# A change to a kernel

A Trainium2 kernel in raw Bass. Each change is traced through the code before it is run; then its result is given, and at the end why.

## The inputs

From the reference program:

~~~python
kernel_name = 'mk_decoder_postln_d1_seqx_r8_1d619e'
~~~

The reference program's inputs, by name, type and shape:

~~~text
x: float32 [4, 256, 128]
ctx_1024: float32 [4, 256, 128]
L0_attn_w_qkv: float32 [128, 384]
L0_attn_b_qkv: float32 [384]
L0_attn_w_out: float32 [128, 128]
L0_attn_b_out: float32 [128]
L0_xattn_Wq: float32 [128, 128]
L0_xattn_bq: float32 [128]
L0_xattn_Wk: float32 [128, 128]
L0_xattn_bk: float32 [128]
L0_xattn_Wv: float32 [128, 128]
L0_xattn_bv: float32 [128]
L0_xattn_Wo: float32 [128, 128]
L0_xattn_bo: float32 [128]
L0_ffn_router_w: float32 [16, 128]
L0_ffn_gate_up_w: float32 [16, 128, 256]
L0_ffn_down_w: float32 [16, 128, 128]
L0_ffn_shared_gate_w: float32 [256, 128]
L0_ffn_shared_up_w: float32 [256, 128]
L0_ffn_shared_down_w: float32 [128, 256]
~~~

## The kernel

This version passes the check below. Parts that the changes do not touch are left out, as marked.

~~~python
from contextlib import ExitStack
import numpy as np
import concourse.bass as bass
from concourse import mybir
F32 = mybir.dt.float32
F32R = mybir.dt.float32r
BF16 = mybir.dt.bfloat16
U32 = mybir.dt.uint32
ALU = mybir.AluOpType
ACT = mybir.ActivationFunctionType
AX = mybir.AxisListType
B, S, D, H, HD = 4, 256, 128, 16, 8
WINDOW = 128
HALF = WINDOW // 2
N_TOK = B * S
P = 128
NT = S // P
E, TOP_K, F = 16, 2, 128
NSH = 2
NE = E + NSH
EPS = 1e-5
SCALE = float(HD) ** -0.5
BAND = P + HALF
MASKED = -1e30
NJ = 2 * B
NPART = 3
ZERO0, NM0 = 64, 96
KS_ROWS, KT_ROWS = 96, 99
AHEAD = 23
VW = 32
CH = 512
NC = N_TOK // CH
PT_RING, W_RING = 8, 6
DOWN_LAG = 3
H_RING = DOWN_LAG + 1
GU_CH = 2 * 2 * F
MOE0 = NJ * H
LAST = MOE0 + NC * NE + 8
BQ, BK, BV, XQ, XQS, XK, XKS, XV = range(8)
WQ, WQS, WK, WKS, WV, WO = range(6)
def is_local(j):
    return j < B
def tasks_at(n):
    out = []
    for j in range(NJ):
        at = {"q": -40, "q_hi": -39, "q_mid": -38, "v": -29, "stack": -31} if is_local(j) else \
             {"v": -29, "q": -34, "q_hi": -33, "q_mid": -31, "stack": -30}
        at.update({"neg_max": H - AHEAD, "nm_turn": H - AHEAD + 3, "o_even": 10, "o_odd": 18,
                   "norm0": 20, "norm1": 22, "o_turn": 24, "proj": 26, "ln": 27, "y_turn": 29})
        if not is_local(j):
            first = 5 * (j - B) - 37 - H * j
            at.update({"k": first, "k_hi": first + 1, "k_mid": first + 3, "route": 31, "gates": 33, "w_turn": 36})
        if j == NJ - 1:
            at.update({"norm0": 19, "norm1": 20, "o_turn": 21, "proj": 22, "ln": 22, "y_turn": 23, "route": 24,
                       "gates": 24, "w_turn": 25})
        out += [(name, j) for name, d in at.items() if n == H * j + d]
    return out
STEPS = range(-48, LAST)
A_TASKS = [t for n in STEPS for t in tasks_at(n) if t[0] in ("q", "k", "v", "nm_turn")]
K_ORDER = [j for n in STEPS for name, j in tasks_at(n) if name == ("q" if is_local(j) else "k")]
E_TASKS = [t for n in STEPS for t in tasks_at(n) if t[0] in ("norm0", "norm1", "o_turn", "proj", "y_turn", "route",
                                                             "w_turn")]
def expert_order(i):
    return (E + i) if i < NSH else i - NSH
def decoder_layer(nc, t, scratch_parts, scratch_w, out):
    ctx = ExitStack()
    with ctx:
        def sb(name, shape, dt=F32):
            return ctx.enter_context(nc.sbuf_tensor(name, shape, dt))
        def sem(name):
            return ctx.enter_context(nc.semaphore(name))
        def bank(name):
            return ctx.enter_context(nc.psum_tensor(name, [P, 512], F32))
        xT, ctxT = sb("xT", [P, N_TOK]), sb("ctxT", [P, N_TOK])
        x_tok = sb("x_tok", [P, B * NT, D])
        w_attn = sb("w_attn", [P, 4, D])
        w_cross = sb("w_cross", [P, 6, D])
        bias = sb("bias", [P, 8])
        out_bias = sb("out_bias", [P, 2, D])
        cos_t, sin_t = sb("cos_t", [P, S]), sb("sin_t", [P, S])
        ident = sb("ident", [P, P])
        ident_b = sb("ident_b", [P, P], BF16)
        band = sb("band", [P, NT * BAND], BF16)
        iota = sb("iota", [P, E])
        w_router = sb("w_router", [P, E])
        w_gu = sb("w_gu", [P, 2, GU_CH])
        w_gu_hi = sb("w_gu_hi", [P, NE * 2 * F], F32R)
        w_gu_lo = sb("w_gu_lo", [P, NE * 2 * F], F32R)
        w_down = sb("w_down", [P, NE, D])
        half_neg = sb("half_neg", [P, NT])
        full = [sb("q_full", [P, S]), sb("k_full", [P, S])]
        rope = [sb("q_rope", [P, 2, S]), sb("k_rope", [P, 2, S])]
        rest = [sb("q_rest", [P, S]), sb("k_rest", [P, S])]
        parts = [sb("q_parts", [P, NPART, S], BF16), sb("k_parts", [P, NPART, S], BF16)]
        q_stack = [sb(f"q_stack{i}", [P, H, S], BF16) for i in range(3)]
        k_stack = [sb(f"k_stack{i}", [P, H, S], BF16) for i in range(3)]
        v_ones = [sb(f"v_ones{i}", [P, NT, H, VW]) for i in range(3)]
        row_max = [sb(f"row_max{i}", [P, NT, H]) for i in range(2)]
        nm_rest = sb("nm_rest", [P, 2, NT, H])
        nm = sb("nm", [P, NT, NPART, H], BF16)
        nm_t = sb("nm_t", [NPART * H, S], BF16)
        probs = sb("probs", [P, PT_RING, NT * S])
        oT = sb("oT", [P, 4, S])
        denom = sb("denom", [P, H])
        o_tok = sb("o_tok", [P, NT, D])
        oT_n = sb("oT_n", [P, S])
        z = sb("z", [P, NT, D])
        stats, mean_var = sb("stats", [P, NT, 6]), sb("mean_var", [P, NT, 2])
        var_eps, rstd = sb("var_eps", [P, NT]), sb("rstd", [P, NT])
        y1, y1_res = sb("y1", [P, B * NT, D]), sb("y1_res", [P, B * NT, D])
        y1T = sb("y1T", [P, N_TOK])
        y2 = sb("y2", [P, B * NT, D])
        y2T = sb("y2T", [P, N_TOK])
        y2T_hi, y2T_lo = sb("y2T_hi", [P, N_TOK], F32R), sb("y2T_lo", [P, N_TOK], F32R)
        logits = sb("logits", [P, NT, E])
        top, top_at = sb("top", [P, NT, 8]), sb("top_at", [P, NT, 8], U32)
        top_f = sb("top_f", [P, NT, 8])
        gate_e, gate_s = sb("gate_e", [P, NT, TOP_K]), sb("gate_s", [P, NT, TOP_K])
        pick = sb("pick", [P, NT, E])
        w_full = sb("w_full", [P, NT, E])
        wT = sb("wT", [E, S])
        w_bc = probs[:, 0:W_RING, :]
        spare = q_stack[0][:, :, :].rearrange("p h s -> p (h s)").bitcast(F32).rearrange("p (a b c) -> p a b c",
                                                                                          a=2, b=2)
        silu, h_raw = spare[:, 0], spare[:, 1]
        h_w = sb("h_w", [P, H_RING, CH])
        spare = k_stack[0][:, 0:8, :].rearrange("p h s -> p (h s)").bitcast(F32).rearrange("p (a n d) -> p a n d",
                                                                                          a=2, d=D)
        z3, y3 = spare[:, 0], spare[:, 1]
        stats3, mean_var3 = sb("stats3", [P, 4, 6]), sb("mean_var3", [P, 4, 2])
        var_eps3, rstd3 = sb("var_eps3", [P, 4]), sb("rstd3", [P, 4])
        half_neg3 = sb("half_neg3", [P, 4])
        ps_s = [bank("ps_s0"), bank("ps_s1")]
        ps_t = [bank("ps_t0"), bank("ps_t1")]
        ps_o = [bank("ps_o0"), bank("ps_o1")]
        ps_a, ps_e = bank("ps_a"), bank("ps_e")
        ld_first, ld_cross, ld_tok = sem("ld_first"), sem("ld_cross"), sem("ld_tok")
        masks_ready = sem("masks_ready")
        ld_gu, ld_down = [sem("ld_gu0"), sem("ld_gu1")], sem("ld_down")
        rows_zero = [sem(f"rows_zero{i}") for i in range(3)]
        ones_fixed, cols_fixed = sem("ones_fixed"), sem("cols_fixed")
        res_ready = sem("res_ready")
        a_filled, e_filled = sem("a_filled"), sem("e_filled")
        roped = [sem("q_roped"), sem("k_roped")]
        full_ready = [sem("q_full_ready"), sem("k_full_ready")]
        hi_ready = [sem("q_hi"), sem("k_hi")]
        rest_ready = [sem("q_rest_ready"), sem("k_rest_ready")]
        mid_ready = [sem("q_mid_ready"), sem("k_mid_ready")]
        lo_ready = [sem("q_lo"), sem("k_lo")]
        scr_written = [sem("q_scr"), sem("k_scr")]
        stacked = [[sem(f"{x}_stacked{i}") for i in range(3)] for x in "qk"]
        v_ready = sem("v_ready")
        s_scored, max_ready = sem("s_scored"), sem("max_ready")
        nm_ready, nm_turned = sem("nm_ready"), sem("nm_turned")
        nm_stacked = [sem(f"nm_stacked{i}") for i in range(2)]
        t_scored, exp_done = sem("t_scored"), sem("exp_done")
        pv_done, o_out = sem("pv_done"), sem("o_out")
        o_norm, o_turned, z_ready = sem("o_norm"), sem("o_turned"), sem("z_ready")
        var_ready, rstd_ready, y_ready = sem("var_ready"), sem("rstd_ready"), sem("y_ready")
        yT_ready, y2_split = sem("yT_ready"), sem("y2_split")
        y1_res_ready = sem("y1_res_ready")
        logits_ready = sem("logits_ready")
        top_ready, gate_exp, w_ready, wT_ready = sem("top_ready"), sem("gate_exp"), sem("w_ready"), sem("wT_ready")
        w_scr = sem("w_scr")
        w_bc_ready = [sem(f"w_bc_ready{i}") for i in range(W_RING)]
        gu_split = sem("gu_split")
        gu_done, silu_done, h_ready, down_done = sem("gu_done"), sem("silu_done"), sem("h_ready"), sem("down_done")
        var3_ready, rstd3_ready, y3_ready = sem("var3_ready"), sem("rstd3_ready"), sem("y3_ready")
        stored = sem("stored")
        dve_step = sem("dve_step")
        pool_step = sem("pool_step")
        def tok(b):
            return slice(b * S, (b + 1) * S)
        def a_turn(name, j):
            return A_TASKS.index((name, j))
        def e_turn(name, j):
            return E_TASKS.index((name, j))
        def turn_of(side, j):
            return K_ORDER.index(j) if side else j
        def q_cols(j, kt):
            return (HALF * kt, BAND) if is_local(j) else (0, S)
        def routed(m):
            return (m // NE) * E + max(0, m % NE - NSH)
        def zero_rows(stack):
            return stack[ZERO0:96, :, :].bitcast(U32)
        block = ctx.enter_context(nc.Block())
        @block.sync
        def _(sp):
            sp.dma_start(w_attn[:, 0:2], t["w_attn"][:, 0:2]).then_inc(ld_first, 16)
            sp.dma_start(xT[:, tok(0)], t["xT"][:, tok(0)]).then_inc(ld_first, 16)
            sp.dma_start(bias[:], t["bias"]).then_inc(ld_first, 16)
            sp.dma_start(w_attn[:, 2:4], t["w_attn"][:, 2:4]).then_inc(ld_tok, 16)
            sp.dma_start(xT[:, S:N_TOK], t["xT"][:, S:N_TOK]).then_inc(ld_tok, 16)
            sp.dma_start(w_cross[:], t["w_cross"]).then_inc(ld_cross, 16)
            sp.dma_start(ctxT[:], t["ctxT"]).then_inc(ld_cross, 16)
            sp.dma_start(cos_t[:], t["cos"]).then_inc(ld_cross, 16)
            sp.dma_start(sin_t[:], t["sin"]).then_inc(ld_cross, 16)
            sp.dma_start(x_tok[:], t["x"].rearrange("(n p) d -> p n d", p=P)).then_inc(ld_tok, 16)
            sp.dma_start(out_bias[:], t["out_bias"].partition_broadcast(P)).then_inc(ld_tok, 16)
            def write_parts(side, j):
                sp.wait_ge(lo_ready[side], turn_of(side, j) + 1)
                sp.wait_ge(mid_ready[side], turn_of(side, j) + 1)
                sp.dma_start(scratch_parts[j, side].rearrange("a p t -> p a t"),
                             parts[side][:, :, :]).then_inc(scr_written[side], 16)
            def read_stack(side, j):
                if j >= 3:
                    sp.wait_ge(t_scored, H * (j - 2))
                else:
                    sp.wait_ge(rows_zero[j], 1)
                sp.wait_ge(scr_written[side], 16 * (turn_of(side, j) + 1))
                src = scratch_parts[j, side].rearrange("a (d h) t -> a d (h t)", d=HD)
                dst = (q_stack, k_stack)[side][j % 3][0:NPART * NPART * HD].rearrange("p h t -> p (h t)")
                if side == 0:
                    sp.dma_start(dst, src.rearrange("a d n -> (a d) n").partition_broadcast(NPART)
                                 ).then_inc(stacked[side][j % 3], 16)
                else:
                    for b in range(NPART):
                        rows = NPART * HD
                        sp.dma_start(dst[rows * b:rows * (b + 1)], src[b].partition_broadcast(NPART)
                                     ).then_inc(stacked[side][j % 3], 16)
            for n in STEPS:
                for name, j in tasks_at(n):
                    if name == "q_mid":
                        write_parts(0, j)
                        if is_local(j):
                            write_parts(1, j)
                    if name == "k_mid":
                        write_parts(1, j)
                    if name == "stack":
                        read_stack(1, j)
                        read_stack(0, j)
                    if name == "stack" and j == 0:
                        sp.dma_start(w_down[:], t["w_down"]).then_inc(ld_down, 16)
                        sp.dma_start(w_router[:], t["w_router"]).then_inc(ld_down, 16)
                        sp.dma_start(iota[:], t["iota"]).then_inc(ld_down, 16)
                if n % 8 == 2 and 0 <= n // 8 < NE // 2:
                    k = n // 8
                    if k >= 2:
                        sp.wait_ge(gu_split, 2 * (k - 1))
                    sp.dma_start(w_gu[:, k % 2, :], t["w_gu"][:, k * GU_CH:(k + 1) * GU_CH]).then_inc(ld_gu[k % 2], 16)
                if n == MOE0:
                    sp.wait_ge(pv_done, 4 * NJ)
                if n >= MOE0:
                    for m in (range(4) if n == MOE0 else [n - MOE0 + 3]):
                        if m >= NC * NE or m % NE < NSH:
                            continue
                        r = routed(m)
                        c = m // NE
                        sp.wait_ge(w_scr, 16 * 2 * (c + 1))
                        if r >= W_RING:
                            prev = r - W_RING
                            sp.wait_ge(h_ready, (prev // E) * NE + prev % E + NSH + 1)
                        sp.dma_start(w_bc[:, r % W_RING, :],
                                     scratch_w[expert_order(m % NE), c * CH:(c + 1) * CH].partition_broadcast(P)
                                     ).then_inc(w_bc_ready[r % W_RING], 16)
                    for c in range(NC):
                        if n == MOE0 + NE * (c + 1) + DOWN_LAG + 4:
                            sp.wait_ge(y3_ready, c + 1)
                            sp.dma_start(out[c * CH:(c + 1) * CH, :].rearrange("(n p) d -> p n d", p=P),
                                         y3[:]).then_inc(stored, 16)
            sp.wait_ge(stored, 16 * NC)
        @block.tensor
        def _(pe):
            def first_scores(j, i):
                unit = H * j + i
                qt, pair = i // 8, i % 8
                k0, width = q_cols(j, qt)
                dst = ps_s[unit % 2]
                if i == 0:
                    pe.wait_ge(stacked[0][j % 3], 16 * (j // 3 + 1))
                    pe.wait_ge(stacked[1][j % 3], 16 * NPART * (j // 3 + 1))
                if unit >= 2:
                    pe.wait_ge(max_ready, unit - 1)
                if is_local(j):
                    if unit == 0:
                        pe.wait_ge(masks_ready, 3)
                    pe.matmul(dst[:, 0:2 * width],
                              ident_b[:, :],
                              band[:, qt * BAND:(qt + 1) * BAND].unsqueeze(1).to_broadcast([P, 2, BAND]),
                              start=True, stop=False, skip_group_check=True)
                for k in range(2):
                    h = 2 * pair + k
                    last = pe.matmul(dst[:, k * width:(k + 1) * width],
                                     q_stack[j % 3][0:KS_ROWS, h, qt * P:(qt + 1) * P],
                                     k_stack[j % 3][0:KS_ROWS, h, k0:k0 + width],
                                     start=not is_local(j), stop=True, skip_group_check=True)
                last.then_inc(s_scored, 1)
            def second_scores(j, h):
                unit = H * j + h
                dst = ps_t[unit % 2]
                if h == 0:
                    pe.wait_ge(nm_stacked[j % 2], 16 * (j // 2 + 1))
                    if j < 3:
                        pe.wait_ge(ones_fixed, j + 1)
                if unit >= 2:
                    pe.wait_ge(exp_done, unit - 1)
                width = q_cols(j, 0)[1]
                if is_local(j):
                    pe.matmul(dst[:, 0:NT * width], ident_b[:, :], band[:, :], start=True, stop=False,
                              skip_group_check=True)
                for kt in range(NT):
                    q0 = q_cols(j, kt)[0]
                    last = pe.matmul(dst[:, kt * width:(kt + 1) * width],
                                     k_stack[j % 3][0:KT_ROWS, h, kt * P:(kt + 1) * P],
                                     q_stack[j % 3][0:KT_ROWS, h, q0:q0 + width],
                                     start=not is_local(j), stop=True, skip_group_check=True)
                last.then_inc(t_scored, 1)
            def weigh_values(j, g):
                pe.wait_ge(exp_done, H * j + 4 * g + 4)
                if g == 0:
                    pe.wait_ge(v_ready, j + 1)
                if g % 2 == 0 and j >= 1:
                    pe.wait_ge(o_out, 2 * (j - 1) + g // 2 + 1)
                for kt in range(NT):
                    q0, width = q_cols(j, kt)
                    for c in range(4):
                        h = 4 * g + c
                        col = (g % 2) * S + q0
                        last = pe.matmul(ps_o[g // 2][32 * c:32 * c + VW, col:col + width],
                                         v_ones[j % 3][:, kt, h, :],
                                         probs[:, (H * j + h) % PT_RING, kt * width:(kt + 1) * width],
                                         start=(kt == 0), stop=(kt == NT - 1), skip_group_check=True)
                last.then_inc(pv_done, 1)
            def turn_a(name, j):
                k = a_turn(name, j)
                if k:
                    last, i = A_TASKS[k - 1]
                    if last == "q" and is_local(i):
                        pe.wait_ge(full_ready[1], turn_of(1, i) + 1)
                    elif last == "q":
                        pe.wait_ge(roped[0], i - B + 1)
                    elif last == "k":
                        pe.wait_ge(roped[1], i - B + 1)
                    elif last == "v":
                        pe.wait_ge(v_ready, i + 1)
                    else:
                        pe.wait_ge(nm_turned, i + 1)
            def turn_e(name, j):
                k = e_turn(name, j)
                if k:
                    last, i = E_TASKS[k - 1]
                    if last in ("norm0", "norm1"):
                        pe.wait_ge(o_norm, 2 * i + int(last[-1]) + 1)
                    elif last == "o_turn":
                        pe.wait_ge(o_turned, i + 1)
                    elif last == "proj":
                        pe.wait_ge(z_ready, i + 1)
                    elif last == "y_turn" and is_local(i):
                        pe.wait_ge(yT_ready, i + 1)
                    elif last == "y_turn":
                        pe.wait_ge(y2_split, i - B + 1)
                    elif last == "route":
                        pe.wait_ge(logits_ready, i - B + 1)
                    else:
                        pe.wait_ge(wT_ready, i - B + 1)
            def task(name, j):
                b = j % B
                if name in ("q", "k"):
                    turn_a(name, j)
                    if is_local(j):
                        if j == 0:
                            pe.wait_ge(ld_first, 48)
                        if j == 1:
                            pe.wait_ge(ld_tok, 64)
                        pairs = [(w_attn[:, 0, :], xT), (w_attn[:, 1, :], xT)]
                    elif name == "q":
                        pe.wait_ge(yT_ready, b + 1)
                        pairs = [(w_cross[:, WQ, :], y1T), (w_cross[:, WQS, :], y1T)]
                    else:
                        pe.wait_ge(ld_cross, 64)
                        pairs = [(w_cross[:, WK, :], ctxT), (w_cross[:, WKS, :], ctxT)]
                    for k, (w, src) in enumerate(pairs):
                        last = pe.matmul(ps_a[:, k * S:(k + 1) * S], w, src[:, tok(b)], start=True, stop=True)
                    last.then_inc(a_filled, 1)
                elif name == "v":
                    turn_a(name, j)
                    src, w = (xT, w_attn[:, 2, :]) if is_local(j) else (ctxT, w_cross[:, WV, :])
                    for kt in range(NT):
                        at = b * S + kt * P
                        last = pe.matmul(ps_a[:, kt * D:(kt + 1) * D], src[:, at:at + P], w, start=True, stop=True)
                    last.then_inc(a_filled, 1)
                elif name == "nm_turn":
                    turn_a(name, j)
                    pe.wait_ge(nm_ready, j + 1)
                    for qt in range(NT):
                        last = pe.transpose(ps_a[0:NPART * H, :].bitcast(BF16)[:, qt * P:(qt + 1) * P],
                                            nm[:, qt].rearrange("p a h -> p (a h)"), ident_b[:, :])
                    last.then_inc(a_filled, 1)
                elif name in ("norm0", "norm1"):
                    turn_e(name, j)
                    qt = int(name[-1])
                    pe.wait_ge(o_out, 2 * j + 2)
                    for g in range(4):
                        last = pe.transpose(ps_e[:, g * P:(g + 1) * P], oT[:, g, qt * P:(qt + 1) * P], ident[:, :])
                    last.then_inc(e_filled, 1)
                elif name == "o_turn":
                    turn_e(name, j)
                    for qt in range(NT):
                        last = pe.transpose(ps_e[:, qt * P:(qt + 1) * P], o_tok[:, qt, :], ident[:, :])
                    last.then_inc(e_filled, 1)
                elif name == "proj":
                    turn_e(name, j)
                    w = w_attn[:, 3, :] if is_local(j) else w_cross[:, WO, :]
                    for qt in range(NT):
                        last = pe.matmul(ps_e[:, qt * D:(qt + 1) * D], oT_n[:, qt * P:(qt + 1) * P], w,
                                         start=True, stop=True)
                    last.then_inc(e_filled, 1)
                elif name == "y_turn":
                    turn_e(name, j)
                    pe.wait_ge(y_ready, j + 1)
                    y = y1 if is_local(j) else y2
                    for qt in range(NT):
                        last = pe.transpose(ps_e[:, qt * P:(qt + 1) * P], y[:, b * NT + qt, :], ident[:, :])
                    last.then_inc(e_filled, 1)
                elif name == "route":
                    turn_e(name, j)
                    pe.wait_ge(yT_ready, j + 1)
                    if j == B:
                        pe.wait_ge(ld_down, 48)
                    for qt in range(NT):
                        at = b * S + qt * P
                        last = pe.matmul(ps_e[:, qt * E:(qt + 1) * E], y2T[:, at:at + P], w_router[:, :],
                                         start=True, stop=True)
                    last.then_inc(e_filled, 1)
                elif name == "w_turn":
                    turn_e(name, j)
                    pe.wait_ge(w_ready, b + 1)
                    for qt in range(NT):
                        last = pe.transpose(ps_e[0:E, qt * P:(qt + 1) * P], w_full[:, qt, :], ident[:, :])
                    last.then_inc(e_filled, 1)
            def gate_up(m):
                c, e = m // NE, expert_order(m % NE)
                banks = (ps_s[m % 2], ps_t[m % 2])
                if m == 0:
                    pe.wait_ge(gu_split, 2 * NE // 2)
                    pe.wait_ge(max_ready, NJ * H)
                    pe.wait_ge(exp_done, NJ * H)
                if m % NE == 0:
                    pe.wait_ge(y2_split, 2 * (c + 1))
                if m >= 2:
                    pe.wait_ge(h_ready, m - 1)
                for k, dst in enumerate(banks):
# ... lines 443 to 447 left out
            def down(m):
                c, e = m // NE, expert_order(m % NE)
                pe.wait_ge(h_ready, m + 1)
                if m == 0:
                    pe.wait_ge(ld_down, 48)
                if m % NE == 0:
                    pe.wait_ge(o_out, 2 * NJ)
                for k in range(CH // P):
                    last = pe.matmul(ps_o[c][:, k * D:(k + 1) * D], h_w[:, m % H_RING, k * P:(k + 1) * P], w_down[:, e, :],
                                     start=(m % NE == 0 and k == 0), stop=(m % NE == NE - 1),
                                     skip_group_check=True)
                last.then_inc(down_done, 1)
# ... lines 460 to 475 left out
        def _(dve):
            chain = [0]
            def link(ins):
                chain[0] += 1
                ins.then_inc(dve_step, 1)
                dve.wait_ge(dve_step, chain[0])
# ... lines 482 to 485 left out
            def maxima(j, i):
                unit = H * j + i
                qt, pair = i // 8, i % 8
                width = q_cols(j, 0)[1]
                dve.wait_ge(s_scored, unit + 1)
                if i == 0 and j >= 2:
                    dve.wait_ge(nm_ready, j - 1)
                dve.tensor_reduce(row_max[j % 2][:, qt, 2 * pair:2 * pair + 2],
                                  ps_s[unit % 2][:, 0:2 * width].rearrange("p (k w) -> p k w", k=2),
                                  AX.X, ALU.max).then_inc(max_ready, 1)
            def rope_side(side, j):
                b0 = (XQ, XK)[side]
                if side == 1:
                    dve.wait_ge(a_filled, a_turn("k", j) + 1)
                else:
                    dve.wait_ge(a_filled, a_turn("q", j) + 1)
                if j > B:
                    dve.wait_ge(full_ready[side], turn_of(side, j - 1) + 1)
                if j == B:
                    dve.wait_ge(ld_cross, 64)
                dve.scalar_tensor_tensor(rope[side][:, 0, :], ps_a[:, 0:S], bias[:, b0:b0 + 1], cos_t[:, :],
                                         ALU.add, ALU.mult)
                dve.scalar_tensor_tensor(rope[side][:, 1, :], ps_a[:, S:2 * S], bias[:, b0 + 1:b0 + 2], sin_t[:, :],
                                         ALU.add, ALU.mult).then_inc(roped[side], 1)
            def layer_norm_stats(src, st, mv, ve, tiles, ready):
                for k in range(tiles):
                    last = dve.bn_stats(st[:, k, :], src[:, k, :])
                link(last)
                for k in range(tiles):
                    last = dve.bn_aggr(mv[:, k, :], st[:, k, :])
                link(last)
                dve.tensor_scalar(ve[:, :], mv[:, :, 1], EPS, None, ALU.add).then_inc(ready, 1)
            def task(name, j):
# ... lines 519 to 542 left out
                if name == "proj":
                    dve.wait_ge(e_filled, e_turn(name, j) + 1)
                    if is_local(j):
                        dve.wait_ge(res_ready, 1)
                        res = x_tok
                    else:
                        dve.wait_ge(y1_res_ready, b + 1)
                        res = y1_res
# ... lines 551 to 555 left out
                if name == "ln":
                    dve.wait_ge(rstd_ready, j + 1)
                    y = y1 if is_local(j) else y2
                    for k in range(NT):
                        last = dve.tensor_scalar(y[:, b * NT + k, :], z[:, k, :], mean_var[:, k, 0:1],
# ... lines 561 to 563 left out
                if name == "y_turn" and not is_local(j):
                    dve.wait_ge(yT_ready, j + 1)
                    dve.tensor_tensor(y2T_lo[:, tok(b)], ps_e[:, 0:S], y2T_hi[:, tok(b)].bitcast(F32),
                                      ALU.subtract).then_inc(y2_split, 1)
                if name == "route":
                    dve.wait_ge(e_filled, e_turn(name, j) + 1)
                    ins = dve.tensor_copy(logits[:, :, :].rearrange("p n e -> p (n e)"), ps_e[:, 0:NT * E])
# ... lines 571 to 579 left out
                    link(dve.tensor_copy(top_f[:, :, :], top_at[:, :, :]))
                if name == "gates":
                    dve.wait_ge(gate_exp, b + 1)
                    link(dve.tensor_scalar(gate_s[:, :, :], gate_e[:, :, :], 1.0, None, ALU.add))
# ... lines 584 to 588 left out
                    if b >= 1:
                        dve.wait_ge(e_filled, e_turn("w_turn", j - 1) + 1)
                    for k in range(NT):
                        last = dve.tensor_scalar(w_full[:, k, :], iota[:, :], top_f[:, k, 1:2], gate_s[:, k, 1:2],
# ... lines 593 to 595 left out
            def hidden(m):
                c, e = m // NE, expert_order(m % NE)
                dve.wait_ge(silu_done, m + 1)
                if m >= H_RING:
                    dve.wait_ge(down_done, m - H_RING + 1)
                dst = h_raw[:, m % 2, :] if e < E else h_w[:, m % H_RING, :]
                ins = dve.tensor_tensor(dst, silu[:, m % 2, :], ps_t[m % 2][:, :], ALU.mult)
                if e < E:
# ... lines 604 to 608 left out
            def last_norm_stats(c):
                dve.wait_ge(down_done, NE * (c + 1))
                if c:
                    dve.wait_ge(y3_ready, c)
                link(dve.tensor_tensor(z3[:, :, :].rearrange("p n d -> p (n d)"), ps_o[c][:, :],
                                       y2[:, 4 * c:4 * c + 4, :].rearrange("p n d -> p (n d)"), ALU.add))
                layer_norm_stats(z3, stats3, mean_var3, var_eps3, 4, var3_ready)
            def last_norm(c):
                dve.wait_ge(rstd3_ready, c + 1)
                if c:
                    dve.wait_ge(stored, 16 * c)
                for k in range(4):
                    last = dve.tensor_scalar(y3[:, k, :], z3[:, k, :], mean_var3[:, k, 0:1], rstd3[:, k:k + 1],
                                             ALU.subtract, ALU.mult)
                last.then_inc(y3_ready, 1)
# ... lines 624 to 637 left out
        def _(act):
            def exponentials(j, h):
                unit = H * j + h
                width = NT * q_cols(j, 0)[1]
                act.wait_ge(t_scored, unit + 1)
                if unit >= PT_RING:
                    act.wait_ge(pv_done, (unit - PT_RING) // 4 + 1)
                act.activation(probs[:, unit % PT_RING, 0:width], ps_t[unit % 2][:, 0:width], ACT.Exp,
                               scale=SCALE).then_inc(exp_done, 1)
            def hi_part(side, j):
                k = turn_of(side, j)
                act.wait_ge(full_ready[side], k + 1)
                if k:
                    act.wait_ge(scr_written[side], 16 * k)
                act.activation(parts[side][:, 0, :], full[side][:, :], ACT.Copy).then_inc(hi_ready[side], 1)
            def mid_part(side, j):
                act.wait_ge(rest_ready[side], turn_of(side, j) + 1)
                act.activation(parts[side][:, 1, :], rest[side][:, :], ACT.Copy).then_inc(mid_ready[side], 1)
            def task(name, j):
# ... lines 657 to 665 left out
                if name == "q_hi":
                    for side in ((0, 1) if is_local(j) else (0,)):
                        hi_part(side, j)
                if name == "k_hi":
                    hi_part(1, j)
                if name == "q_mid":
                    for side in ((0, 1) if is_local(j) else (0,)):
                        mid_part(side, j)
                if name == "k_mid":
                    mid_part(1, j)
                if name == "v":
                    act.wait_ge(a_filled, a_turn(name, j) + 1)
                    if j < 3:
                        act.wait_ge(cols_fixed, j + 1)
                    else:
                        act.wait_ge(pv_done, 4 * (j - 2))
                    act.activation(v_ones[j % 3][:, :, :, 0:HD],
# ... lines 683 to 701 left out
                if name == "o_turn":
                    act.wait_ge(e_filled, e_turn(name, j) + 1)
                    col = BV if is_local(j) else XV
                    act.activation(oT_n[:, :], ps_e[:, 0:S], ACT.Identity,
                                   bias=bias[:, col:col + 1]).then_inc(o_turned, 1)
                if name == "y_turn":
                    act.wait_ge(e_filled, e_turn(name, j) + 1)
                    if is_local(j):
                        act.activation(y1T[:, tok(b)], ps_e[:, 0:S], ACT.Copy).then_inc(yT_ready, 1)
                    else:
                        act.activation(y2T[:, tok(b)], ps_e[:, 0:S], ACT.Copy)
                        act.activation(y2T_hi[:, tok(b)], ps_e[:, 0:S], ACT.Copy).then_inc(yT_ready, 1)
                if name == "route":
                    act.wait_ge(top_ready, b + 1)
                    act.activation(gate_e[:, :, :], top[:, :, 0:TOP_K], ACT.Exp, scale=-1.0).then_inc(gate_exp, 1)
                if name == "w_turn":
                    act.wait_ge(e_filled, e_turn(name, j) + 1)
                    if b:
# ... lines 720 to 723 left out
            def gate(m):
                act.wait_ge(gu_done, m + 1)
                if m == 0:
                    act.wait_ge(t_scored, NJ * H)
                if m >= 2:
                    act.wait_ge(h_ready, m - 1)
                act.activation(silu[:, m % 2, :], ps_s[m % 2][:, :], ACT.Silu).then_inc(silu_done, 1)
            for n in STEPS:
                if n in (-28, -22):
                    i = 1 if n == -28 else 2
                    act.memzero(zero_rows(q_stack[i]))
                    act.memzero(zero_rows(k_stack[i])).then_inc(rows_zero[i], 1)
# ... lines 736 to 742 left out
        def _(pool):
# ... lines 744 to 754 left out
            pool.wait_ge(pool_step, 5)
            for k in range(NT):
                cols = band[:, k * BAND:(k + 1) * BAND]
                last = pool.affine_select(out=cols, in_=cols, compare_op=ALU.is_ge, fill=MASKED,
                                          base=HALF * (1 - k), pattern=[[1, BAND]], channel_multiplier=-1)
            last.then_inc(masks_ready, 1)
            pool.memset(half_neg[:], -0.5)
            pool.memset(half_neg3[:], -0.5).then_inc(pool_step, 1)
            for i in range(3):
                pool.memset(v_ones[i][:, :, :, HD + 1:VW], 0.0)
                pool.memset(v_ones[i][:, :, :, HD:HD + 1], 1.0).then_inc(cols_fixed, 1)
            def split(side, j):
                k = turn_of(side, j)
                pool.wait_ge(hi_ready[side], k + 1)
                if k:
                    pool.wait_ge(lo_ready[side], k)
                    pool.wait_ge(mid_ready[side], k)
                pool.tensor_tensor(rest[side][:, :], full[side][:, :], parts[side][:, 0, :],
                                   ALU.subtract).then_inc(rest_ready[side], 1)
            def lo_part(side, j):
                pool.wait_ge(mid_ready[side], turn_of(side, j) + 1)
                pool.wait_ge(rest_ready[side], turn_of(side, j) + 1)
                pool.tensor_tensor(parts[side][:, 2, :], rest[side][:, :], parts[side][:, 1, :],
                                   ALU.subtract).then_inc(lo_ready[side], 1)
            def sum_rope(side, j):
                pool.wait_ge(roped[side], j - B + 1)
                pool.wait_ge(rest_ready[side], turn_of(side, j))
                pool.tensor_tensor(full[side][:, :], rope[side][:, 0, :], rope[side][:, 1, :],
                                   ALU.add).then_inc(full_ready[side], 1)
            def task(name, j):
                b = j % B
                if name == "q" and not is_local(j):
                    sum_rope(0, j)
                if name == "k":
                    sum_rope(1, j)
                if name == "q_hi":
                    for side in ((0, 1) if is_local(j) else (0,)):
                        split(side, j)
                if name == "k_hi":
                    split(1, j)
                if name == "q_mid":
                    for side in ((0, 1) if is_local(j) else (0,)):
                        lo_part(side, j)
                if name == "k_mid":
                    lo_part(1, j)
                if name == "proj":
                    pool.wait_ge(var_ready, j + 1)
                    if j:
                        pool.wait_ge(y_ready, j)
                    pool.tensor_tensor(rstd[:, :], var_eps[:, :], half_neg[:, :], ALU.pow).then_inc(rstd_ready, 1)
                if name == "y_turn" and is_local(j):
                    pool.wait_ge(y_ready, j + 1)
                    pool.tensor_tensor(y1_res[:, b * NT:(b + 1) * NT, :], y1[:, b * NT:(b + 1) * NT, :],
                                       out_bias[:, 1, :].unsqueeze(1).to_broadcast([P, NT, D]),
                                       ALU.add).then_inc(y1_res_ready, 1)
            def split_weights(k):
                cols = slice(k * GU_CH, (k + 1) * GU_CH)
                pool.wait_ge(ld_gu[k % 2], 16 * (k // 2 + 1))
                pool.tensor_scalar(w_gu_hi[:, cols], w_gu[:, k % 2, :], 1.0, 0.0, ALU.mult,
                                   ALU.add).then_inc(gu_split, 1)
                pool.wait_ge(gu_split, 2 * k + 1)
                pool.tensor_tensor(w_gu_lo[:, cols], w_gu[:, k % 2, :], w_gu_hi[:, cols].bitcast(F32),
                                   ALU.subtract).then_inc(gu_split, 1)
            for n in STEPS:
                if n == -20:
                    pool.wait_ge(ld_tok, 64)
                    pool.tensor_tensor(x_tok[:, :, :], x_tok[:, :, :],
                                       out_bias[:, 0, :].unsqueeze(1).to_broadcast([P, B * NT, D]),
                                       ALU.add).then_inc(res_ready, 1)
                    pool.wait_ge(pool_step, 6)
                for name, j in tasks_at(n):
                    task(name, j)
                if n >= 4 and n % 8 == 4 and n // 8 < NE // 2:
                    split_weights(n // 8)
                for c in range(NC):
                    if n == MOE0 + NE * (c + 1) + DOWN_LAG:
                        pool.wait_ge(var3_ready, c + 1)
                        if c:
                            pool.wait_ge(y3_ready, c)
                        pool.tensor_tensor(rstd3[:, :], var_eps3[:, :], half_neg3[:, :],
                                           ALU.pow).then_inc(rstd3_ready, 1)
def _layouts(inp):
    c = np.ascontiguousarray
    def by_dim(w):
        return w.reshape(w.shape[:-1] + (H, HD)).swapaxes(-1, -2).reshape(w.shape)
    def swap_halves(w):
        s = w.shape
        return by_dim(w.reshape(s[:-1] + (H, 2, HD // 2))[..., ::-1, :].reshape(s))
    x = inp["x"].reshape(N_TOK, D)
    wq, wk, wv, wo = (inp[f"L0_xattn_W{n}"].T for n in "qkvo")
    bq, bk, bv = (inp[f"L0_xattn_b{n}"] for n in "qkv")
    bqkv = inp["L0_attn_b_qkv"]
    wqkv = inp["L0_attn_w_qkv"].reshape(D, 3, D)
    gu = np.concatenate([
        inp["L0_ffn_gate_up_w"].transpose(1, 0, 2).reshape(D, E * 2 * F),
        np.stack([inp["L0_ffn_shared_gate_w"].reshape(NSH, F, D), inp["L0_ffn_shared_up_w"].reshape(NSH, F, D)],
                 axis=1).transpose(3, 0, 1, 2).reshape(D, NSH * 2 * F)], axis=1)
    down = np.concatenate([
        inp["L0_ffn_down_w"].transpose(1, 0, 2),
        inp["L0_ffn_shared_down_w"].T.reshape(NSH, F, D).transpose(1, 0, 2)], axis=1)
    return {
        "x": c(x), "xT": c(x.T), "ctxT": c(inp["ctx_1024"].reshape(N_TOK, D).T),
        "w_attn": c(np.stack([by_dim(wqkv[:, 0]), by_dim(wqkv[:, 1]), wqkv[:, 2], inp["L0_attn_w_out"]], axis=1)),
        "w_cross": c(np.stack([by_dim(wq), swap_halves(wq), by_dim(wk), swap_halves(wk), wv, wo], axis=1)),
        "bias": c(np.stack([by_dim(bqkv[0:D]), by_dim(bqkv[D:2 * D]), bqkv[2 * D:], by_dim(bq), swap_halves(bq),
                            by_dim(bk), swap_halves(bk), bv], axis=1)),
        "out_bias": c(np.stack([inp["L0_attn_b_out"], inp["L0_xattn_bo"]])),
        "w_router": c(inp["L0_ffn_router_w"].T), "w_gu": c(gu), "w_down": c(down),
    }
def _tables():
    inv_freq = (1.0 / 10000.0 ** (np.arange(0, HD, 2, dtype=np.float32) / np.float32(HD))).astype(np.float32)
    angle = np.arange(S, dtype=np.float32)[None, :] * inv_freq[:, None]
    cos, sin = np.cos(angle).astype(np.float32), np.sin(angle).astype(np.float32)
    return {
        "cos": np.repeat(np.concatenate([cos, cos]), H, axis=0),
        "sin": np.repeat(np.concatenate([-sin, sin]), H, axis=0),
        "iota": np.tile(np.arange(E, dtype=np.float32), (P, 1)),
    }
def kernel(**inputs):
    import concourse.bacc as _bacc
    from concourse import mybir as _mybir
    from concourse.bass_utils import run_bass_kernel_spmd as _run
    arrays = {**_layouts({k: np.asarray(v) for k, v in inputs.items()}), **_tables()}
    nc = _bacc.Bacc("TRN2", target_bir_lowering=False, num_devices=1)
    t = {n: nc.dram_tensor(n + "_dram", a.shape, _mybir.dt.from_np(a.dtype), kind="ExternalInput").ap()
         for n, a in arrays.items()}
    scratch_parts = nc.dram_tensor("scratch_parts", [NJ, 2, NPART, P, S], _mybir.dt.bfloat16).ap()
    scratch_w = nc.dram_tensor("scratch_w", [E, N_TOK], _mybir.dt.float32).ap()
    out = nc.dram_tensor("out_dram", [N_TOK, D], _mybir.dt.float32, kind="ExternalOutput").ap()
    decoder_layer(nc, t, scratch_parts, scratch_w, out)
    r = _run(nc, [{n + "_dram": a for n, a in arrays.items()}], core_ids=[0])
    return r.results[0]["out_dram"].reshape(B, S, D)
~~~

## The check

Each version is built for the chip and then run in the instruction-level simulator with its race detector on. The run must end, and the outputs must be finite and agree with the reference within bounds. A version can fail by a data race, a semaphore race, a deadlock, NaN or inf, wrong values, a read of memory that it has not written, or a refusal by the build. The simulator fills memory that was never written with NaN and refuses most reads of bytes that still belong to an earlier tile. The race detector takes semaphore waits and drains, with what follows from them, as order. Queue order serves between TensorE's matmuls and transposes, except in the row-tile case below; on another engine it does not order a compute instruction's write after an earlier compute instruction's read, whatever the distance. It also counts as data races, when nothing orders them, two engines on one PSUM bank and 32-partition quadrant, reads included; two matmuls from different row tiles of one tiling mode into one bank and quadrant; and two Pool instructions in which different Q7 cores both read or both write the same 16 partitions, the cores being counted from each operand's start partition. A wait on an engine's compute instruction covers its earlier compute instructions. Most reads of SBUF or PSUM bytes last written under another tensor's name are refused, padding included.

## Change 1, to the kernel above

~~~diff
--- before.py
+++ after.py
@@ -48,8 +48,7 @@
         at.update({"neg_max": H - AHEAD, "nm_turn": H - AHEAD + 3, "o_even": 10, "o_odd": 18,
                    "norm0": 20, "norm1": 22, "o_turn": 24, "proj": 26, "ln": 27, "y_turn": 29})
         if not is_local(j):
-            first = 5 * (j - B) - 37 - H * j
-            at.update({"k": first, "k_hi": first + 1, "k_mid": first + 3, "route": 31, "gates": 33, "w_turn": 36})
+            at.update({"k": -48, "k_hi": -46, "k_mid": -44, "route": 31, "gates": 33, "w_turn": 36})
         if j == NJ - 1:
             at.update({"norm0": 19, "norm1": 20, "o_turn": 21, "proj": 22, "ln": 22, "y_turn": 23, "route": 24,
                        "gates": 24, "w_turn": 25})
@@ -134,7 +133,7 @@
         ps_t = [bank("ps_t0"), bank("ps_t1")]
         ps_o = [bank("ps_o0"), bank("ps_o1")]
         ps_a, ps_e = bank("ps_a"), bank("ps_e")
-        ld_first, ld_cross, ld_tok = sem("ld_first"), sem("ld_cross"), sem("ld_tok")
+        ld_first, ld_v, ld_cross, ld_tok = sem("ld_first"), sem("ld_v"), sem("ld_cross"), sem("ld_tok")
         masks_ready = sem("masks_ready")
         ld_gu, ld_down = [sem("ld_gu0"), sem("ld_gu1")], sem("ld_down")
         rows_zero = [sem(f"rows_zero{i}") for i in range(3)]
@@ -189,12 +188,8 @@
             sp.dma_start(w_attn[:, 0:2], t["w_attn"][:, 0:2]).then_inc(ld_first, 16)
             sp.dma_start(xT[:, tok(0)], t["xT"][:, tok(0)]).then_inc(ld_first, 16)
             sp.dma_start(bias[:], t["bias"]).then_inc(ld_first, 16)
-            sp.dma_start(w_attn[:, 2:4], t["w_attn"][:, 2:4]).then_inc(ld_tok, 16)
+            sp.dma_start(w_attn[:, 2:4], t["w_attn"][:, 2:4]).then_inc(ld_v, 16)
             sp.dma_start(xT[:, S:N_TOK], t["xT"][:, S:N_TOK]).then_inc(ld_tok, 16)
-            sp.dma_start(w_cross[:], t["w_cross"]).then_inc(ld_cross, 16)
-            sp.dma_start(ctxT[:], t["ctxT"]).then_inc(ld_cross, 16)
-            sp.dma_start(cos_t[:], t["cos"]).then_inc(ld_cross, 16)
-            sp.dma_start(sin_t[:], t["sin"]).then_inc(ld_cross, 16)
             sp.dma_start(x_tok[:], t["x"].rearrange("(n p) d -> p n d", p=P)).then_inc(ld_tok, 16)
             sp.dma_start(out_bias[:], t["out_bias"].partition_broadcast(P)).then_inc(ld_tok, 16)
             def write_parts(side, j):
@@ -230,6 +225,10 @@
                         read_stack(1, j)
                         read_stack(0, j)
                     if name == "stack" and j == 0:
+                        sp.dma_start(w_cross[:], t["w_cross"]).then_inc(ld_cross, 16)
+                        sp.dma_start(ctxT[:], t["ctxT"]).then_inc(ld_cross, 16)
+                        sp.dma_start(cos_t[:], t["cos"]).then_inc(ld_cross, 16)
+                        sp.dma_start(sin_t[:], t["sin"]).then_inc(ld_cross, 16)
                         sp.dma_start(w_down[:], t["w_down"]).then_inc(ld_down, 16)
                         sp.dma_start(w_router[:], t["w_router"]).then_inc(ld_down, 16)
                         sp.dma_start(iota[:], t["iota"]).then_inc(ld_down, 16)
@@ -361,7 +360,7 @@
                         if j == 0:
                             pe.wait_ge(ld_first, 48)
                         if j == 1:
-                            pe.wait_ge(ld_tok, 64)
+                            pe.wait_ge(ld_tok, 48)
                         pairs = [(w_attn[:, 0, :], xT), (w_attn[:, 1, :], xT)]
                     elif name == "q":
                         pe.wait_ge(yT_ready, b + 1)
@@ -374,6 +373,8 @@
                     last.then_inc(a_filled, 1)
                 elif name == "v":
                     turn_a(name, j)
+                    if j == 0:
+                        pe.wait_ge(ld_v, 16)
                     src, w = (xT, w_attn[:, 2, :]) if is_local(j) else (ctxT, w_cross[:, WV, :])
                     for kt in range(NT):
                         at = b * S + kt * P
@@ -817,7 +818,7 @@
                                    ALU.subtract).then_inc(gu_split, 1)
             for n in STEPS:
                 if n == -20:
-                    pool.wait_ge(ld_tok, 64)
+                    pool.wait_ge(ld_tok, 48)
                     pool.tensor_tensor(x_tok[:, :, :], x_tok[:, :, :],
                                        out_bias[:, 0, :].unsqueeze(1).to_broadcast([P, B * NT, D]),
                                        ALU.add).then_inc(res_ready, 1)
~~~

### Trace

1. Hunks in order.
 - `tasks_at`: cross `k`, `k_hi`, `k_mid` move to offsets -48, -46, -44. This alters `A_TASKS`, `K_ORDER`, `a_turn` and `turn_of(1, j)`, hence the targets on `a_filled`, `full_ready[1]`, `hi_ready[1]`, `rest_ready[1]`, `mid_ready[1]`, `lo_ready[1]` and `scr_written[1]`.
 - New semaphore `ld_v`.
 - `w_attn[:, 2:4]` load signals `ld_v`; four `ld_cross` loads leave the preamble.
 - The same four loads reappear at `stack` of j=0.
 - PE wait at q of j=1: `ld_tok` 64 becomes 48.
 - PE `v` of j=0 waits `ld_v` 16.
 - Pool wait at n=-20: `ld_tok` 64 becomes 48.

2. Task steps. Cross `k` falls at n = 16j-48: 16, 32, 48, 64 for j=4..7. `k_hi` falls at 18, 34, 50, 66 and `k_mid` at 20, 36, 52, 68. All lie inside `STEPS`, so none is dropped. Local `q` is at -40, -24, -8, 8, so `K_ORDER` is 0,1,2,3,4,5,6,7 and `turn_of(1, j)` equals j. Every j occurs once.

3. Is K ready before its use? `read_stack(1, j)` for cross j runs at 16j-30: 34 for j=4, 82 for j=7. Its scratch write comes at 20 and 68. On SP the write precedes the read, and `sp.wait_ge(scr_written[side], 16 * (turn_of(side, j) + 1))` asks for 80 at j=4, met by the writes of turns 0..4. SP makes those writes at -38, -22, -6, 10, 20, which is turn order. The DRAM dependence is closed by a full count.

4. `ps_a` handover. Around the first moved task the sequence is q3 (8), nm_turn1 (12), k4 (16), v3 (19), nm_turn2 (28), q4 (30), k5 (32), v4 (35). No two of these share a step: residues mod 16 are 8 for local q, 14 for cross q, 0 for k, 3 for v, 12 for nm_turn. At k4 PE waits `nm_turned` 2. At v3 it waits `roped[1]` 1. At k5 it waits `roped[0]` 1. At k7 (64) the previous task is q6 (62), so it waits `roped[0]` 3. At the start, v0 (-29) now follows q0 directly and waits `full_ready[1]` 1, the same form that k4 used after q0 before. The lines that fill `full` for local j are left out. That wait form is unchanged, so no new consumer appears.

5. Rope buffers. For k4 DVE waits `a_filled` and, at `j == B`, `ld_cross` 64. For k5 it also waits `full_ready[1]` at `turn_of(1, 4) + 1` = 5, so Pool has summed k4 out of `rope[1]`. For k7 the value is 7. Can a local increment stand in for a cross one? All four local turns come first. `sum_rope(1, 4)` waits `rest_ready[1]` 4, which follows all local `full` contents having been made and read, so increments 1..4 precede the fifth. No wait can be met by the wrong increment.

6. The single-buffered `full[1]`, `rest[1]`, `parts[1]`. Trip j=4, k=4: Pool's sum at 16 waits `roped[1]` 1 and `rest_ready[1]` 4 (split of j=3 at step 9). ACT `hi_part` at 18 waits `full_ready[1]` 5 and `scr_written[1]` 64 (the j=3 write, SP step 10), so overwriting part 0 follows its DMA read. `split` waits `hi_ready[1]` 5, `lo_ready[1]` 4, `mid_ready[1]` 4. `mid_part` and `lo_part` stand behind `rest_ready[1]` 5 and thus behind the same DMA wait. Trip j=7: targets are `rest_ready` 7, `scr_written` 112, `full_ready` 8, all one step behind their producers. The write-after-read hazards each have a semaphore.

7. Could SP stall the chain? At n=17 `read_stack(1, 3)` waits `t_scored` 16. At 18 the weight load k=2 waits `gu_split` 2, from Pool step 4. At 20 `write_parts(1, 4)` waits `lo_ready[1]` 5 and `mid_ready[1]` 5. Which later event would units 0..15 need? They need, among others, stacks of j=0 (issued at -31), `exp_done` and the maxima; none of these depends on SP step 17 or on k4. At 34, `t_scored` 32 needs j=1 only. Then `k_hi` of j=5 at ACT step 34 needs `scr_written[1]` 80, which SP issued at 20, ahead of that wait. The exact steps of the score units are in left-out lines. From `AHEAD` and the printed offsets, unit n appears to belong near step n, and then no cycle closes.

8. Pool and PE at the moved steps. Pool's sum at 16 waits on DVE's rope of step 16, which waits on PE's k4, which waits on `nm_turned` 2 and `ld_cross`. None needs a later Pool instruction. Pool at 20 runs `lo_part` before `split_weights(2)`, so the weight wait does not stand ahead of the K part. At 36 `lo_part(1, 5)` again precedes `split_weights(4)`.

9. The moved loads. `w_cross`, `ctxT`, `cos_t`, `sin_t` are issued at n=-31, after `read_stack` of j=0. That stack waits `rows_zero[0]` and `scr_written` 16 on each side, both from local work that needs only `ld_first`. First readers: PE k4 at 16 with `pe.wait_ge(ld_cross, 64)`; cross q at 30 and v4 at 35 follow on PE; DVE's `cos_t` and `sin_t` at k4 follow its own 64. Four loads times 16 is 64, a full total.

10. `ld_tok` now has three loads: xT rest, `x_tok`, `out_bias`, making 48. Both printed waits say 48. A leftover 64 would hang; none is printed. The PE wait at -24 precedes the first use of `xT` beyond `tok(0)` (q1 itself; v1 is at -13). Pool at -20 covers `x_tok` and `out_bias`.

11. Does removing the early `ld_cross` wait strip cover from another reader? v0 at -29 reads `w_attn[:, 2, :]` before q1's wait at -24, and formerly followed k4, whose `ld_cross` wait stood between. That is exactly the exposed place. `if j == 0: pe.wait_ge(ld_v, 16)` runs before v0's matmuls, so the bytes have landed. Slot 3 is read by `proj` at 26, later on PE. Slots 0 and 1, `xT[:, tok(0)]` and `bias` are behind `ld_first` 48, which ACT and DVE inherit through `a_filled`. Identity and mask tiles have their own `masks_ready` wait.

12. Legality: no operand or engine changes, no memory grows, and one semaphore is added to roughly a hundred where 256 exist.

13. Weighing: order, counts and first readers all close on printed lines. The riskiest access is v0's read of `w_attn[:, 2, :]`, closed by the new `ld_v` wait; next is the K parts reuse, closed by `scr_written` 16k. Residual doubt lies in the left-out local `full` writes and score schedule. The forecast is that the version ends with right values.

Verdict before the run: it passes the check (chance of passing: 91 in 100).

### Result

The version passed the check.

## Why change 1 passed

A near version failed with a data race:

~~~text
RaceCondition: Single-core race (core 0)
READ(w_attn) without proper synchronization with prior op WRITE(w_attn) that updates ld_tok to 16, but this READ only waited on ld_tok >= 0. The prior op is SDMA packets on HWDGE queue of SP (qSPDynamicHW) engines 0,1,2,3,4,5,6,7,8,9,10,11,12,13,14,15 (#3 on engine 0).
Prior Instruction I-55 :  SP DMACopy out=[dt.float32@w_attn_set+256:[[512, 128], [1, 256]]] in=[dt.float32@w_attn_dram_set+256:[[512, 128], [1, 256]]] queue=qSPDynamicHW mode=Copy oob_is_err=True cce_op=AluOpType.bypass single_packet=False ant_dge_precooked=True  update:S[ld_tok]+=16
[cut]
~~~

From that version to this one (the hunks that bear on the fault; 3 others are left out):

~~~diff
--- before.py
+++ after.py
@@ -49,6 +49,5 @@
                    "norm0": 20, "norm1": 22, "o_turn": 24, "proj": 26, "ln": 27, "y_turn": 29})
         if not is_local(j):
-            first = (-28 if j == B else H * j - 48) - H * j
-            at.update({"k": first, "k_hi": first + 1, "k_mid": first + 3, "route": 31, "gates": 33, "w_turn": 36})
+            at.update({"k": -48, "k_hi": -46, "k_mid": -44, "route": 31, "gates": 33, "w_turn": 36})
         if j == NJ - 1:
             at.update({"norm0": 19, "norm1": 20, "o_turn": 21, "proj": 22, "ln": 22, "y_turn": 23, "route": 24,
@@ -135,5 +134,5 @@
         ps_o = [bank("ps_o0"), bank("ps_o1")]
         ps_a, ps_e = bank("ps_a"), bank("ps_e")
-        ld_first, ld_cross, ld_tok = sem("ld_first"), sem("ld_cross"), sem("ld_tok")
+        ld_first, ld_v, ld_cross, ld_tok = sem("ld_first"), sem("ld_v"), sem("ld_cross"), sem("ld_tok")
         masks_ready = sem("masks_ready")
         ld_gu, ld_down = [sem("ld_gu0"), sem("ld_gu1")], sem("ld_down")
@@ -190,10 +189,6 @@
             sp.dma_start(xT[:, tok(0)], t["xT"][:, tok(0)]).then_inc(ld_first, 16)
             sp.dma_start(bias[:], t["bias"]).then_inc(ld_first, 16)
-            sp.dma_start(w_attn[:, 2:4], t["w_attn"][:, 2:4]).then_inc(ld_tok, 16)
+            sp.dma_start(w_attn[:, 2:4], t["w_attn"][:, 2:4]).then_inc(ld_v, 16)
             sp.dma_start(xT[:, S:N_TOK], t["xT"][:, S:N_TOK]).then_inc(ld_tok, 16)
-            sp.dma_start(w_cross[:], t["w_cross"]).then_inc(ld_cross, 16)
-            sp.dma_start(ctxT[:], t["ctxT"]).then_inc(ld_cross, 16)
-            sp.dma_start(cos_t[:], t["cos"]).then_inc(ld_cross, 16)
-            sp.dma_start(sin_t[:], t["sin"]).then_inc(ld_cross, 16)
             sp.dma_start(x_tok[:], t["x"].rearrange("(n p) d -> p n d", p=P)).then_inc(ld_tok, 16)
             sp.dma_start(out_bias[:], t["out_bias"].partition_broadcast(P)).then_inc(ld_tok, 16)
@@ -375,4 +374,6 @@
                 elif name == "v":
                     turn_a(name, j)
+                    if j == 0:
+                        pe.wait_ge(ld_v, 16)
                     src, w = (xT, w_attn[:, 2, :]) if is_local(j) else (ctxT, w_cross[:, WV, :])
                     for kt in range(NT):
~~~

The change could most easily have broken at the `v` task of j=0, at step -29. It reads `w_attn[:, 2, :]`, and the only wait on that load now stands right before it: `if j == 0: pe.wait_ge(ld_v, 16)`, paired with `.then_inc(ld_v, 16)`.

In the kernel before, the load counted on `ld_tok`, and PE's first `ld_tok` wait came at q of j=1, step -24, after v0. What protected v0 was k of j=4 at step -37, with `pe.wait_ge(ld_cross, 64)`. Those four loads were issued after `w_attn[:, 2:4]` on the same queue. The DMA page says an increment lands only after every earlier write from that SDMA engine, so the wait likely covered the weights too.

The near version put k of j=4 at -28, one step after v0. Its message names the write at `w_attn_set+256`, size 256, which is slots 2 and 3, and a read that "only waited on ld_tok >= 0". The reading instruction is cut; it is likely v0's matmul.

The rule that decides, from the check and the DMA page: the reader of a load on SP's queue, as here, needs a wait from which the load's completion follows. Moved K parts stay ordered by `sp.wait_ge(scr_written[side], 16 * (turn_of(side, j) + 1))` and `act.wait_ge(scr_written[side], 16 * k)`.

On a chip. No chip run of this version is shown, and a pass in the simulator leaves that open.

The trace in hindsight. The forecast was right, and step 11 decided it: v0 lost the cover of k4's `ld_cross` wait and `ld_v` replaces it.

Step 6 is false in "all one step behind their producers". `full_ready[1]` 8 comes from j=7's own sum at 64, awaited at 66; `rest_ready[1]` 7 comes from the split at 50, awaited at 64; `scr_written[1]` 112 comes from the write at 52, awaited at 66.

Step 7 is false in "needs j=1 only": `t_scored` 32 counts 16 units of j=0 and 16 of j=1.

Step 12 is false in "roughly a hundred": the printed names give 78 before the change, 79 after.

Steps 4, 7 and 9 rested partly on left-out lines (local `full` writes, score schedule, `rows_zero[0]`). The pass settles those doubts for the simulator.

To carry over. When a change moves a task that carries a DMA wait later on a queue, list the reads between its old and new place and find, for each, a remaining wait that implies the full increment of the load it reads.
